# Attention block: ordering of the value-block preparation against the first tile's probability transposes on the tensor engine

A Trainium2 kernel in raw Bass, reviewed for correctness before it was run.

## The reference

~~~python
import numpy as np
import jax
import jax.numpy as jnp
def _softmax(x, axis=-1):
    return jax.nn.softmax(x, axis=axis)
def _gelu(x):
    return jax.nn.gelu(x, approximate=True)
def _silu(x):
    return jax.nn.silu(x)
def _sigmoid(x):
    return jax.nn.sigmoid(x)
def _layernorm(x, axis=-1, eps=1e-05):
    m = jnp.mean(x, axis=axis, keepdims=True)
    v = jnp.var(x, axis=axis, keepdims=True)
    return (x - m) / jnp.sqrt(v + eps)
def _scatter_add(tgt, idx, src, axis=0):
    return tgt.at[idx].add(src)
def _segment_sum(src, seg, n):
    return jax.ops.segment_sum(src, seg, n)
kernel_name = 'mk_xattn_ffn_d2_seqx_r4_8f4743'
def setup_inputs(seed: int=0):
    np.random.seed(seed)
    _w = jnp.asarray
    def _rec_inputs():
        import jax
        import jax.numpy as jnp
        _rk = jax.random.key(seed)
        x = -0.0002928 + 1 * jax.random.normal(jax.random.fold_in(_rk, 1), (4, 1024, 256), jnp.float32)
        _lenS = 1024 - jax.random.randint(jax.random.fold_in(_rk, 7), (4,), 0, max(1, 1024 // 4) + 1, jnp.int32)
        _lenS2 = 77 - jax.random.randint(jax.random.fold_in(_rk, 8), (4,), 0, max(1, 77 // 4) + 1, jnp.int32)
        _ctx_1024P = jax.random.normal(jax.random.fold_in(_rk, 11), (4, 16, 256), jnp.float32)
        _ctx_1024c = jax.random.dirichlet(jax.random.fold_in(_rk, 511), 0.3 * jnp.ones((16,), jnp.float32), (4, 77))
        _ctx_1024t = jnp.einsum('bsk,bkd->bsd', _ctx_1024c, _ctx_1024P)
        _ctx_1024t = _ctx_1024t * jax.lax.rsqrt(jnp.mean(jnp.square(_ctx_1024t)) + 1e-12) * 0.953939
        ctx_1024 = 4.13588e-05 + 0.999923 * (_ctx_1024t + 0.3 * jax.random.normal(jax.random.fold_in(_rk, 611), (4, 77, 256), jnp.float32))
        _validS = jnp.arange(1024)[None, :] < _lenS[:, None]
        _validS2 = jnp.arange(77)[None, :] < _lenS2[:, None]
        _causal = jnp.tril(jnp.ones((1024, 1024), dtype=bool))
        mask_BxSxS2_ik0 = jnp.where(jnp.broadcast_to(_validS2[:, None, :], (4, 1024, 77)), 0, 1).astype(jnp.int32)
        return (x, ctx_1024, mask_BxSxS2_ik0)
    x, ctx_1024, mask_BxSxS2_ik0 = _rec_inputs()
    def _L0_xattn_setup():
        import jax, jax.numpy as jnp
        import numpy as np
        HIDDEN = 256
        NUM_HEADS = 16
        HEAD_DIM = HIDDEN // NUM_HEADS
        SCALE = 1.0 / float(np.sqrt(HEAD_DIM))
        key = jax.random.key(seed)
        ks = jax.random.split(key, 10)
        B, SQ, SKV = (2, 512, 1024)
        init = 0.02
        return {'query_states': jax.random.normal(ks[0], (B, SQ, HIDDEN), dtype=jnp.float32), 'key_value_states': jax.random.normal(ks[1], (B, SKV, HIDDEN), dtype=jnp.float32), 'Wq': jax.random.normal(ks[2], (HIDDEN, HIDDEN), dtype=jnp.float32) * init, 'bq': jnp.zeros((HIDDEN,), dtype=jnp.float32), 'Wk': jax.random.normal(ks[3], (HIDDEN, HIDDEN), dtype=jnp.float32) * init, 'bk': jnp.zeros((HIDDEN,), dtype=jnp.float32), 'Wv': jax.random.normal(ks[4], (HIDDEN, HIDDEN), dtype=jnp.float32) * init, 'bv': jnp.zeros((HIDDEN,), dtype=jnp.float32), 'Wo': jax.random.normal(ks[5], (HIDDEN, HIDDEN), dtype=jnp.float32) * init, 'bo': jnp.zeros((HIDDEN,), dtype=jnp.float32)}
    _L0_xattn_all = _L0_xattn_setup()
    _L0_xattn_in = {k: v for k, v in _L0_xattn_all.items() if k in ('Wq', 'bq', 'Wk', 'bk', 'Wv', 'bv', 'Wo', 'bo')}
    del _L0_xattn_all
    def _L0_ffn_setup():
        import jax, jax.numpy as jnp
        import numpy as np
        B, S, D_MODEL, D_FF = (4, 512, 256, 1024)
        def _quantum_transform(hidden, theta, w_real, w_imag):
            imag = w_imag * jnp.sin(theta + hidden * 0.1)
            quantum_phase = jnp.cos(theta) * w_real + jnp.sin(theta) * w_imag
            return hidden + quantum_phase * imag * 0.1
        key = jax.random.key(seed)
        ks = jax.random.split(key, 8)
        return {'x': jax.random.normal(ks[0], (B, S, D_MODEL), dtype=jnp.float32), 'W1': jax.random.normal(ks[1], (D_MODEL, D_FF), dtype=jnp.float32) * (1.0 / np.sqrt(D_MODEL)), 'b1': jnp.zeros((D_FF,), dtype=jnp.float32), 'quantum_phases': jax.random.normal(ks[2], (D_FF,), dtype=jnp.float32) * (2.0 * np.pi), 'quantum_weights_real': jax.random.normal(ks[3], (D_FF,), dtype=jnp.float32) * 0.1, 'quantum_weights_imag': jax.random.normal(ks[4], (D_FF,), dtype=jnp.float32) * 0.1, 'W2': jax.random.normal(ks[5], (D_FF, D_MODEL), dtype=jnp.float32) * (1.0 / np.sqrt(D_FF)), 'b2': jnp.zeros((D_MODEL,), dtype=jnp.float32)}
    _L0_ffn_all = _L0_ffn_setup()
    _L0_ffn_in = {k: v for k, v in _L0_ffn_all.items() if k in ('W1', 'b1', 'quantum_phases', 'quantum_weights_real', 'quantum_weights_imag', 'W2', 'b2')}
    del _L0_ffn_all
    def _L1_xattn_setup():
        import jax, jax.numpy as jnp
        import numpy as np
        B, NKV, NQ, D, H = (4, 512, 256, 256, 16)
        HD = D // H
        key = jax.random.key(seed)
        ks = jax.random.split(key, 9)
        s = 0.02
        return {'x': jax.random.normal(ks[0], (B, NKV, D), jnp.float32), 'y': jax.random.normal(ks[1], (B, NQ, D), jnp.float32), 'mask': jax.random.randint(ks[2], (B, NQ, NKV), 0, 2, jnp.int32), 'W_kv': jax.random.normal(ks[3], (D, 2 * D), jnp.float32) * s, 'b_kv': jnp.zeros((2 * D,), jnp.float32), 'W_q': jax.random.normal(ks[4], (D, D), jnp.float32) * s, 'b_q': jnp.zeros((D,), jnp.float32), 'W_o': jax.random.normal(ks[5], (D, D), jnp.float32) * s, 'b_o': jnp.zeros((D,), jnp.float32)}
    _L1_xattn_all = _L1_xattn_setup()
    _L1_xattn_in = {k: v for k, v in _L1_xattn_all.items() if k in ('W_kv', 'b_kv', 'W_q', 'b_q', 'W_o', 'b_o')}
    del _L1_xattn_all
    def _L1_ffn_setup():
        import jax, jax.numpy as jnp
        import numpy as np
        BLOCK = 16
        _GRID = jnp.array([0.0, 0.5, 1.0, 1.5, 2.0, 3.0, 4.0, 6.0], dtype=jnp.float32)
        _MID = jnp.array([0.25, 0.75, 1.25, 1.75, 2.5, 3.5, 5.0], dtype=jnp.float32)
        def fp4_quant_dequant(x):
            shape = x.shape
            xb = x.reshape(shape[:-1] + (shape[-1] // BLOCK, BLOCK))
            scale = jnp.max(jnp.abs(xb), axis=-1, keepdims=True) / 6.0
            scale = jnp.maximum(scale, jnp.float32(1e-12))
            xn = xb / scale
            idx = jnp.searchsorted(_MID, jnp.abs(xn))
            q = _GRID[idx] * jnp.sign(xn) * scale
            return q.reshape(shape)
        def fp4_linear(x, w):
            xq = fp4_quant_dequant(x)
            wq = fp4_quant_dequant(w)
            return jnp.einsum('bsk,nk->bsn', xq, wq)
        key = jax.random.key(seed)
        k1, k2, k3, k4 = jax.random.split(key, 4)
        H, I = (256, 704)
        x = jax.random.normal(k1, (4, 1024, H), dtype=jnp.float32)
        w_gate = jax.random.normal(k2, (I, H), dtype=jnp.float32) * 0.02
        w_up = jax.random.normal(k3, (I, H), dtype=jnp.float32) * 0.02
        w_down = jax.random.normal(k4, (H, I), dtype=jnp.float32) * 0.02
        return {'x': x, 'w_gate': w_gate, 'w_up': w_up, 'w_down': w_down}
    _L1_ffn_all = _L1_ffn_setup()
    _L1_ffn_in = {k: v for k, v in _L1_ffn_all.items() if k in ('w_gate', 'w_up', 'w_down')}
    del _L1_ffn_all
    return {'x': x, 'ctx_1024': ctx_1024, 'mask_BxSxS2_ik0': mask_BxSxS2_ik0, 'L0_xattn_Wq': _L0_xattn_in['Wq'], 'L0_xattn_bq': _L0_xattn_in['bq'], 'L0_xattn_Wk': _L0_xattn_in['Wk'], 'L0_xattn_bk': _L0_xattn_in['bk'], 'L0_xattn_Wv': _L0_xattn_in['Wv'], 'L0_xattn_bv': _L0_xattn_in['bv'], 'L0_xattn_Wo': _L0_xattn_in['Wo'], 'L0_xattn_bo': _L0_xattn_in['bo'], 'L0_ffn_W1': _L0_ffn_in['W1'], 'L0_ffn_b1': _L0_ffn_in['b1'], 'L0_ffn_quantum_phases': _L0_ffn_in['quantum_phases'], 'L0_ffn_quantum_weights_real': _L0_ffn_in['quantum_weights_real'], 'L0_ffn_quantum_weights_imag': _L0_ffn_in['quantum_weights_imag'], 'L0_ffn_W2': _L0_ffn_in['W2'], 'L0_ffn_b2': _L0_ffn_in['b2'], 'L1_xattn_W_kv': _L1_xattn_in['W_kv'], 'L1_xattn_b_kv': _L1_xattn_in['b_kv'], 'L1_xattn_W_q': _L1_xattn_in['W_q'], 'L1_xattn_b_q': _L1_xattn_in['b_q'], 'L1_xattn_W_o': _L1_xattn_in['W_o'], 'L1_xattn_b_o': _L1_xattn_in['b_o'], 'L1_ffn_w_gate': _L1_ffn_in['w_gate'], 'L1_ffn_w_up': _L1_ffn_in['w_up'], 'L1_ffn_w_down': _L1_ffn_in['w_down']}
def reference(x, ctx_1024, mask_BxSxS2_ik0, L0_xattn_Wq, L0_xattn_bq, L0_xattn_Wk, L0_xattn_bk, L0_xattn_Wv, L0_xattn_bv, L0_xattn_Wo, L0_xattn_bo, L0_ffn_W1, L0_ffn_b1, L0_ffn_quantum_phases, L0_ffn_quantum_weights_real, L0_ffn_quantum_weights_imag, L0_ffn_W2, L0_ffn_b2, L1_xattn_W_kv, L1_xattn_b_kv, L1_xattn_W_q, L1_xattn_b_q, L1_xattn_W_o, L1_xattn_b_o, L1_ffn_w_gate, L1_ffn_w_up, L1_ffn_w_down):
    import jax
    import jax.numpy as jnp
    def _L0_xattn_ref(query_states, key_value_states, Wq, bq, Wk, bk, Wv, bv, Wo, bo):
        import jax, jax.numpy as jnp
        import numpy as np
        HIDDEN = 256
        NUM_HEADS = 16
        HEAD_DIM = HIDDEN // NUM_HEADS
        SCALE = 1.0 / float(np.sqrt(HEAD_DIM))
        B, SQ, _ = query_states.shape
        _, SKV, _ = key_value_states.shape
        q = query_states @ Wq.T + bq
        k = key_value_states @ Wk.T + bk
        v = key_value_states @ Wv.T + bv
        q = q.reshape(B, SQ, NUM_HEADS, HEAD_DIM).transpose(0, 2, 1, 3) * SCALE
        k = k.reshape(B, SKV, NUM_HEADS, HEAD_DIM).transpose(0, 2, 1, 3)
        v = v.reshape(B, SKV, NUM_HEADS, HEAD_DIM).transpose(0, 2, 1, 3)
        scores = jnp.einsum('bhqd,bhkd->bhqk', q, k)
        attn = jax.nn.softmax(scores, axis=-1)
        ctx = jnp.einsum('bhqk,bhkd->bhqd', attn, v)
        ctx = ctx.transpose(0, 2, 1, 3).reshape(B, SQ, HIDDEN)
        return ctx @ Wo.T + bo
    def _L0_ffn_ref(x, W1, b1, quantum_phases, quantum_weights_real, quantum_weights_imag, W2, b2):
        import jax, jax.numpy as jnp
        import numpy as np
        B, S, D_MODEL, D_FF = (4, 512, 256, 1024)
        def _quantum_transform(hidden, theta, w_real, w_imag):
            imag = w_imag * jnp.sin(theta + hidden * 0.1)
            quantum_phase = jnp.cos(theta) * w_real + jnp.sin(theta) * w_imag
            return hidden + quantum_phase * imag * 0.1
        hidden = jnp.einsum('bsd,df->bsf', x, W1) + b1
        q = _quantum_transform(hidden, quantum_phases, quantum_weights_real, quantum_weights_imag)
        act = jax.nn.relu(q)
        return jnp.einsum('bsf,fd->bsd', act, W2) + b2
    def _L1_xattn_ref(x, y, mask, W_kv, b_kv, W_q, b_q, W_o, b_o):
        import jax, jax.numpy as jnp
        import numpy as np
        B, NKV, NQ, D, H = (4, 512, 256, 256, 16)
        HD = D // H
        b, nkv, _ = x.shape
        nq = y.shape[1]
        kv = x @ W_kv + b_kv
        q = y @ W_q + b_q
        kv = kv.reshape(b, nkv, H, 2 * HD).transpose(0, 2, 1, 3)
        q = q.reshape(b, nq, H, HD).transpose(0, 2, 1, 3)
        k, v = (kv[..., :HD], kv[..., HD:])
        scores = jnp.einsum('bhqd,bhkd->bhqk', q, k) / jnp.sqrt(jnp.float32(HD))
        scores = jnp.where(mask[:, None, :, :] == 0, jnp.float32(-1e+20), scores)
        attn = jax.nn.softmax(scores, axis=-1)
        vals = jnp.einsum('bhqk,bhkd->bhqd', attn, v)
        vals = vals.transpose(0, 2, 1, 3).reshape(b, nq, D)
        return vals @ W_o + b_o
    def _L1_ffn_ref(x, w_gate, w_up, w_down):
        import jax, jax.numpy as jnp
        import numpy as np
        BLOCK = 16
        _GRID = jnp.array([0.0, 0.5, 1.0, 1.5, 2.0, 3.0, 4.0, 6.0], dtype=jnp.float32)
        _MID = jnp.array([0.25, 0.75, 1.25, 1.75, 2.5, 3.5, 5.0], dtype=jnp.float32)
        def fp4_quant_dequant(x):
            shape = x.shape
            xb = x.reshape(shape[:-1] + (shape[-1] // BLOCK, BLOCK))
            scale = jnp.max(jnp.abs(xb), axis=-1, keepdims=True) / 6.0
            scale = jnp.maximum(scale, jnp.float32(1e-12))
            xn = xb / scale
            idx = jnp.searchsorted(_MID, jnp.abs(xn))
            q = _GRID[idx] * jnp.sign(xn) * scale
            return q.reshape(shape)
        def fp4_linear(x, w):
            xq = fp4_quant_dequant(x)
            wq = fp4_quant_dequant(w)
            return jnp.einsum('bsk,nk->bsn', xq, wq)
        gate = fp4_linear(x, w_gate)
        y = fp4_linear(x, w_up)
        h = jax.nn.silu(gate) * y
        return fp4_linear(h, w_down)
    x = x + _L0_xattn_ref(_layernorm(x, axis=-1), ctx_1024, L0_xattn_Wq, L0_xattn_bq, L0_xattn_Wk, L0_xattn_bk, L0_xattn_Wv, L0_xattn_bv, L0_xattn_Wo, L0_xattn_bo)
    x = x + _L0_ffn_ref(_layernorm(x, axis=-1), L0_ffn_W1, L0_ffn_b1, L0_ffn_quantum_phases, L0_ffn_quantum_weights_real, L0_ffn_quantum_weights_imag, L0_ffn_W2, L0_ffn_b2)
    x = x + _L1_xattn_ref(ctx_1024, _layernorm(x, axis=-1), mask_BxSxS2_ik0, L1_xattn_W_kv, L1_xattn_b_kv, L1_xattn_W_q, L1_xattn_b_q, L1_xattn_W_o, L1_xattn_b_o)
    x = x + _L1_ffn_ref(_layernorm(x, axis=-1), L1_ffn_w_gate, L1_ffn_w_up, L1_ffn_w_down)
    return x
_drawn_inputs = setup_inputs
def setup_inputs(seed=0):
    import zlib
    import numpy as np
    out = dict(_drawn_inputs(seed))
    spreads = {'L0_xattn_bq': (0.0, 0.8),
     'L0_xattn_bk': (0.0, 2.0),
     'L0_xattn_bv': (0.0, 0.1),
     'L0_xattn_bo': (0.0, 0.1),
     'L0_ffn_b1': (0.0, 0.1),
     'L0_ffn_b2': (0.0, 0.1),
     'L1_xattn_b_kv': (0.0, 0.314),
     'L1_xattn_b_q': (0.0, 2.0),
     'L1_xattn_b_o': (0.0, 0.1)}
    factors = {'L0_xattn_Wq': 8.0,
     'L0_xattn_Wk': 8.0,
     'L0_ffn_quantum_phases': 8.0,
     'L0_ffn_quantum_weights_real': 35.628,
     'L0_ffn_quantum_weights_imag': 8.0,
     'L1_xattn_W_q': 21.365}
    for name, (base, spread) in spreads.items():
        noise = np.random.default_rng([zlib.crc32(name.encode()), seed]).standard_normal(out[name].shape)
        drawn = base * np.exp(spread * noise) if base else spread * noise
        out[name] = jnp.asarray(drawn.astype(out[name].dtype))
    for name, factor in factors.items():
        out[name] = (out[name] * factor).astype(out[name].dtype)
    return out
~~~

## The kernel before

This version failed with a data race:

~~~text
PsumBankConflict: PSUM bank conflict (core 0): DVE READ(a0_psT0) and the earlier PE WRITE(a0_psT0) both use PSUM bank 3, partitions 0-31, and nothing orders them: the earlier instruction is PE instruction #96 and engine DVE is only synchronized with PE instructions through #78. Two engines may not access one 2048-byte PSUM bank within the same 32-partition quadrant at the same time, reads included and whether or not their bytes overlap (here partitions 0-127 on PE and 0-127 on DVE): the bank is one single-ported RAM per partition and the hardware does not arbitrate. On trn2 the NEFF runs to completion and NRT reports TRAINIUM_NC_ERROR_TYPE_PSUM_COLLISION (NRT_EXEC_COMPLETED_WITH_ERR, code 1004), a colliding read can return corrupted data and a colliding Activation or DVE write is mostly dropped; measured for every pairing of a PE write, an Activation read or write and a DVE read or write in one block, clean across quadrants and across banks. Order the two with a semaphore wait, or put them on different banks. (neuron-cc's scheduler fences such pairs, in a pass concourse does not run; Tile serializes the accesses to each PSUM bank.)
Prior Instruction I-2569 :  PE Matmult out=[dt.float32@a0_psT0_set+384:[[512, 128], [1, 128]]] in=[dt.float32@ident_set:[[128, 128], [1, 128]], dt.float32@a0_shifted_set+384:[[2560, 128], [1, 128]]] start_tensor_calc=True stop_tensor_calc=True is_transpose=True tile_size=(128, 128) tile_position=(0, 0)  update:S[a0_prob_mm]++1
[cut]
~~~

Parts that the change does not touch are left out, as marked.

~~~python
from contextlib import ExitStack
import concourse.bass as bass
from concourse import mybir
P = 128
ALU = mybir.AluOpType
ACT = mybir.ActivationFunctionType
AX = mybir.AxisListType
F32 = mybir.dt.float32
BF16 = mybir.dt.bfloat16
I32 = mybir.dt.int32
F32R = mybir.dt.float32r
B, S, D, KV = 4, 1024, 256, 77
H, HD = 16, 16
FF0, FF1 = 1024, 704
KC = D // P
R = S // P
T = B * R
HK = H * KV
NCH = -(-HK // P)
HKP = NCH * P
CH = [c * P // KV for c in range(NCH)]
NJ = 3
VW = HD + 1
QB = 16
V_SLOTS = [(c, h, max(CH[c], 8 * h), min(CH[c] + NJ, 8 * h + 8)) for c in range(NCH) for h in range(KC)
           if CH[c] < 8 * h + 8 and CH[c] + NJ > 8 * h]
DVE_KEYS = 5
NF1 = -(-FF1 // P)
SCORE_BANKS = [(0, 6), (6, 12), (12, 16)]
EXP_GROUPS = [(0, 4), (4, 8), (8, 10)]
MAGIC = 1.5 * 2.0 ** 23
TWO_PI = 6.283185307179586
PI_IN = 3.1415925
MASKED = -1e20
ATT_FIRST, ATT_LAST, ATT_LOOP_FROM, ATT_LOOP_TO = -3, T + 2, 5, T - 3
GU_COLS = 2 * NF1 * D
W4_COLS = GU_COLS + KC * NF1 * P
W4_PIECES = ATT_LOOP_TO - ATT_LOOP_FROM
PIECE = W4_COLS // W4_PIECES
PB = PIECE // QB
# ... lines 41 to 52 left out
def build(nc, x_in, ctx_in, mask_in, att0_in, att1_in, w1_in, w2_in, w4_in, cols_in, rows_in,
          blockmask_in, headmask_in, ident_in, out):
    with ExitStack() as ctx:
        def sb(name, shape, dt=F32):
            return ctx.enter_context(nc.sbuf_tensor(name, shape, dt))
        def sem(name):
            return ctx.enter_context(nc.semaphore(name))
# ... lines 60 to 79 left out
        def own(stack, name, shape, dt=F32):
            g[name] = stack.enter_context(nc.sbuf_tensor(name, shape, dt))
# ... lines 82 to 99 left out
class Context:
    def __init__(self, nc, sem, g, l, ctx, psK, psVT, psV):
        self.nc, self.g, self.l, self.psK, self.psVT, self.psV = nc, g, l, psK, psVT, psV
        self.k_mm, self.k_high, self.k_low, self.vT_mm, self.vT_ready, self.v_mm, self.vblk_done = (
            sem(f"b{l}_{n}") for n in ("k_mm", "k_high", "k_low", "vT_mm", "vT_ready", "v_mm", "vblk_done"))
        self.bias_mm, self.bias_done, self.wo_high, self.first_keys, self.more_keys = (
            sem(f"b{l}_{n}") for n in ("bias_mm", "bias_done", "wo_high", "first_keys", "more_keys"))
        self.kTs = ctx.enter_context(nc.sbuf_tensor(f"b{l}_kTs", [P, 2, KC, B * KV], F32R))
        self.vT = ctx.enter_context(nc.sbuf_tensor(f"b{l}_vT", [P, KC, B, 3 * KV], F32))
# ... lines 109 to 127 left out
    def value_transposes(self, pe):
        pe.wait_ge(self.vT_ready, KC)
        for n, (c, h, _, _) in enumerate(V_SLOTS):
            if n == 1:
                pe.wait_ge(self.bias_done, 1)
            if n >= 4:
                pe.wait_ge(self.vblk_done, n - 3)
            off = (c * P) % KV
            for b in range(B):
# ... lines 137 to 187 left out
    def values(self, dve):
        nc, l, g = self.nc, self.l, self.g
        vb = g["vblk"][:].rearrange("p b (n w) -> p b n w", w=VW)
        if l == 0:
            nc.vector.tensor_copy(vb[:, :, :, HD:VW],
                                  g["blockmask"][:, :].unsqueeze(1).unsqueeze(3).broadcast_to([P, B, NCH * NJ, 1]))
        for n, (c, h, h0, h1) in enumerate(V_SLOTS):
            dve.wait_ge(self.v_mm, n + 1)
            i0, width, col = c * NJ + h0 - CH[c], h1 - h0, (h0 - 8 * h) * HD
            nc.vector.tensor_tensor(
# ... lines 198 to 200 left out
                g["blockmask"][:, i0:i0 + width].unsqueeze(1).unsqueeze(3).broadcast_to([P, B, width, HD]),
                ALU.mult).then_inc(self.vblk_done, 1)
class Inputs:
    def __init__(self, nc, sem, g, ctx):
# ... lines 205 to 208 left out
        self.ang = ctx.enter_context(nc.sbuf_tensor("ang", [P, 4, 16], F32))
# ... lines 210 to 327 left out
def attention(nc, sem, l, g):
# ... lines 329 to 331 left out
    ROW = 2 * l
    with ExitStack() as ctx:
        def sb(name, shape, dt=F32):
            return ctx.enter_context(nc.sbuf_tensor(f"a{l}_{name}", shape, dt))
        def ps(name, shape, dt=F32):
            return ctx.enter_context(nc.psum_tensor(f"a{l}_{name}", shape, dt))
# ... lines 338 to 367 left out
        FIRST, LAST, LOOP_FROM, LOOP_TO = ATT_FIRST, ATT_LAST, ATT_LOOP_FROM, ATT_LOOP_TO
# ... lines 369 to 371 left out
        def quarters_of(i):
            return {1: (0,), 2: (1,), 3: (2, 3)}.get(i, ()) if l == 0 else ()
        context = Context(nc, sem, g, l, ctx, psS[0:2], psT, (psO, psY, *psT))
        inputs = Inputs(nc, sem, g, ctx) if l == 0 else None
        KEY_STEPS = 12
        with nc.Block() as block:
            @block.vector
            def _(dve):
# ... lines 380 to 442 left out
                    if piece_of(i) is not None:
                        w4_scales(nc, dve, g, piece_of(i), u, 1)
                    if valid(i + 1):
                        wait(dve, q_high, i + 2)
                        for k in range(KC):
                            last = nc.vector.scalar_tensor_tensor(
                                qTs[:, v, 1, k, :], psQ[:, k * P:(k + 1) * P],
                                cols[:, C_BQ + 2 * l + k:C_BQ + 2 * l + k + 1], qTs[:, v, 0, k, :].bitcast(F32),
                                ALU.add, ALU.subtract)
                        last.then_inc(q_low, 1)
                    if piece_of(i) is not None:
                        w4_scales(nc, dve, g, piece_of(i), u, 2)
                    if valid(i + 2):
                        normalise(i + 2, u)
                    if piece_of(i) is not None:
                        w4_scales(nc, dve, g, piece_of(i), u, 3)
                    if valid(i + 3):
                        nc.vector.bn_aggr(mv[:, v, :], st[:, v, :]).then_inc(mv_ready, 1)
                    for n in quarters_of(i):
                        w_low_parts(nc, dve, g, n)
                    if valid(i - 2):
                        residual(i - 2)
                    if piece_of(i) is not None:
                        w4_powers(nc, dve, g, piece_of(i), u)
                nc.vector.memset(shifted[:, 0, HK:HKP], 0.0).then_inc(pad_set, 1)
                nc.vector.memset(shifted[:, 1, HK:HKP], 0.0).then_inc(pad_set, 1)
                def masks(b):
                    part = slice(b * R * KV, (b + 1) * R * KV)
                    if b == 0:
                        dve.wait_ge(g["in_mask"], 16 * B)
                    nc.vector.tensor_scalar(mb[:, part], mask[:, part], 0.0, MASKED, ALU.is_equal, ALU.mult
                                            ).then_inc(mb_set, 1)
                if inputs:
                    inputs.angles(dve)
                step(-3, 1)
                context.key_lows(dve)
                step(-2, 0)
                if inputs:
                    dve.wait_ge(inputs.in_const, 16 * 4)
                context.first_keys_on_vector(dve)
                context.bias_row(dve)
                if l:
                    masks(0)
                step(-1, 1)
                for i in range(0, LAST):
                    step(i, i % 2)
                    if i == 0:
                        context.values(dve)
                    if i == 1:
                        context.projection_low(dve)
                    if i == 4 and inputs:
                        inputs.coefficients(dve)
                    if l and 0 < i < B:
                        masks(i)
            if l == 0:
                @block.sync
                def _(sp):
                    inputs.loads(sp)
                    sp.wait_ge(g["w_split"], 4)
                    sp.dma_start(g["w4"][:], g["w4_in"]).then_inc(g["in_w4"], 16)
            if l:
                @block.sync
                def _(sp):
                    for b in range(B):
                        sp.dma_start(mask[:, b * R * KV:(b + 1) * R * KV],
                                     g["mask_in"][b].rearrange("(p r) k -> p (r k)", r=R)).then_inc(g["in_mask"], 16)
            @block.gpsimd
            def _(pool):
                def step(i, u):
                    t = i + 3
                    if piece_of(i) is not None:
                        w4_scale_up(nc, pool, g, piece_of(i), u)
                    if valid(t):
                        v = 1 - u
                        wait(pool, mv_ready, t + 1)
                        nc.gpsimd.tensor_tensor(rstd[:, v, :], mv[:, v, 1:2], expo[:, 1:2], ALU.add).then_inc(ve_set, 1)
                        wait(pool, ve_set, t + 1)
                        nc.gpsimd.tensor_tensor(rstd[:, v, :], rstd[:, v, :], expo[:, 0:1], ALU.pow
                                                ).then_inc(rstd_ready, 1)
                    if valid(t - 1):
                        wait(pool, xhat_ready, t)
                        if t == 1:
                            pool.wait_ge(context.bias_done, 1)
                        nc.gpsimd.tensor_tensor(x[:, t - 1, :], x[:, t - 1, :], rows[:, ROW, :], ALU.add
                                                ).then_inc(bias_added, 1)
                    if piece_of(i) is not None:
                        w4_rounding(nc, pool, g, piece_of(i), u)
                if inputs:
                    inputs.fill(pool)
                for i in range(FIRST, LAST):
                    step(i, i % 2)
            @block.scalar
            def _(act):
                def step(i, u):
                    v = 1 - u
                    if valid(i + 1):
                        t = i + 1
                        wait(act, xT_mm, t + 1)
                        wait(act, q_mm, t - 1)
                        nc.scalar.copy(xTs[:, v, :], psQ[:, 0:KC * P]).then_inc(xT_copied, 1)
                    if valid(i - 2):
                        t = i - 2
                        wait(act, oT_mm, t + 1)
                        wait(act, y_mm, t - 1)
                        nc.scalar.copy(oTs[:, u, 0, :], psY[:, 0:KC * P]).then_inc(oT_high, 1)
                    for n in quarters_of(i):
                        w_high_parts(nc, act, g, n)
                    for n, (c0, c1) in enumerate(EXP_GROUPS):
                        t = i - 1
                        if valid(t):
                            wait(act, prob_mm, 3 * t + n + 1)
                            if n == 0:
                                wait(act, pv_mm, t - 1)
                            nc.scalar.activation(prob[:, v, c0 * P:c1 * P], psT[(3 * v + n) % 2][:, 0:(c1 - c0) * P],
                                                 ACT.Exp, scale=scale).then_inc(prob_ready, 1)
                        if n == 0 and valid(i + 1):
                            t = i + 1
                            wait(act, q_mm, t + 1)
                            wait(act, score_mm, 3 * (t - 1))
                            for k in range(KC):
                                last = nc.scalar.activation(qTs[:, v, 0, k, :], psQ[:, k * P:(k + 1) * P], ACT.Identity,
                                                            bias=cols[:, C_BQ + 2 * l + k:C_BQ + 2 * l + k + 1])
                            last.then_inc(q_high, 1)
                if inputs:
                    inputs.constants(act)
                    inputs.sines(act)
                    act.wait_ge(inputs.in_const, 16 * 4)
                if l:
                    act.wait_ge(g["in_w1"], 16)
                context.key_copies(act)
                context.first_keys_on_scalar(act)
                for i in range(FIRST, 0):
                    step(i, i % 2)
                context.value_copies(act)
                for i in range(0, LAST):
                    step(i, i % 2)
                    if i == 0:
                        context.projection_high(act)
                    if i < KEY_STEPS:
                        context.later_keys(act, 2 * i)
                        context.later_keys(act, 2 * i + 1)
            @block.tensor
            def _(pe):
                def scores(t, u):
                    wait(pe, q_low, t + 1)
                    if t == 0:
                        pe.wait_ge(context.first_keys, 8)
                    elif t % R == 0:
                        pe.wait_ge(context.more_keys, 8 * (t // R))
                    if l and t % R == 0:
                        pe.wait_ge(mb_set, t // R + 1)
                    for n, (h0, h1) in enumerate(SCORE_BANKS):
                        wait(pe, shifted_ready, 3 * (t - 1) + n + 1)
                        if l:
                            nc.tensor.matmul(psS[n][:, 0:(h1 - h0) * KV].rearrange("p (h k) -> p h k", k=KV), identb[:],
                                             mb[:, t * KV:(t + 1) * KV].unsqueeze(1).broadcast_to([P, h1 - h0, KV]),
                                             start=True, stop=False, skip_group_check=True)
                        for k in range(KC):
                            a, b = max(h0, 8 * k), min(h1, 8 * k + 8)
                            if a < b:
                                for m, (p, r) in enumerate(((1, 0), (0, 1), (0, 0))):
                                    mm = nc.tensor.matmul(psS[n][:, (a - h0) * KV:(b - h0) * KV], qTs[:, u, p, k, :],
                                                          kblk[:, r, t // R, k, (a - 8 * k) * KV:(b - 8 * k) * KV],
                                                          start=(l == 0 and m == 0), stop=(m == 2),
                                                          skip_group_check=True)
                        mm.then_inc(score_mm, 1)
                def transpose_pair(dst, src, done):
                    for k in range(KC):
                        mm = nc.tensor.transpose(dst[:, k * P:(k + 1) * P], src[:, k * P:(k + 1) * P], ident[:])
                    mm.then_inc(done, 1)
                def queries(t, u):
                    if valid(t):
                        wait(pe, xT_copied, t + 1)
                        for h in range(KC):
                            for k in range(KC):
                                mm = nc.tensor.matmul(psQ[:, h * P:(h + 1) * P], wat[:, k, h * P:(h + 1) * P],
                                                      xTs[:, u, k * P:(k + 1) * P],
                                                      start=(k == 0), stop=(k == KC - 1))
                        mm.then_inc(q_mm, 1)
                def attended(t, u):
                    wait(pe, on_ready, t + 1)
                    wait(pe, x_done, t)
                    transpose_pair(psY, on[:, u, :], oT_mm)
                def step(i, u):
                    v = 1 - u
                    if valid(i):
                        scores(i, u)
                    if valid(i + 1):
                        t = i + 1
                        wait(pe, xhat_ready, t + 1)
                        wait(pe, q_low, t)
                        transpose_pair(psQ, xhat[:, v, :], xT_mm)
                    if valid(i - 2) and i != T:
                        attended(i - 2, u)
                    if valid(i - 1):
                        t = i - 1
                        for n, (c0, c1) in enumerate(EXP_GROUPS):
                            if n == 0:
                                wait(pe, pad_set, 2)
                                wait(pe, shifted_ready, 3 * t + 3)
                            wait(pe, prob_ready, 3 * t + n - 1)
                            for c in range(c0, c1):
                                mm = nc.tensor.transpose(psT[(3 * v + n) % 2][:, (c - c0) * P:(c - c0 + 1) * P],
                                                         shifted[:, v, c * P:(c + 1) * P], ident[:])
                            mm.then_inc(prob_mm, 1)
                            if n == 0:
                                queries(i + 1, v)
                    else:
                        queries(i + 1, v)
                    if i == T:
                        attended(i - 2, u)
                    if valid(i - 2):
                        t = i - 2
                        wait(pe, oT_low, t + 1)
                        terms = [(k, a, b) for k in range(KC) for a, b in ((1, 0), (0, 1), (0, 0))]
                        for m, (k, a, b) in enumerate(terms):
                            mm = nc.tensor.matmul(psY[:, 0:D], oTs[:, u, a, k * P:(k + 1) * P], wo[:, b, k, :],
                                                  start=(m == 0), stop=(m == len(terms) - 1))
                        mm.then_inc(y_mm, 1)
                    if valid(i - 1):
                        t = i - 1
                        wait(pe, on_ready, t)
                        if t == 0:
                            pe.wait_ge(context.vblk_done, len(V_SLOTS))
                        for c in range(NCH):
                            for n, (c0, _) in enumerate(EXP_GROUPS):
                                if c == c0:
                                    wait(pe, prob_ready, 3 * t + n + 1)
                            n = min(NJ, H - CH[c])
                            mm = nc.tensor.matmul(psO[:, CH[c] * VW:(CH[c] + n) * VW], prob[:, v, c * P:(c + 1) * P],
                                                  vblk[:, t // R, c * NJ * VW:(c * NJ + n) * VW],
                                                  start=(c == 0), stop=(c == NCH - 1), skip_group_check=True)
                        mm.then_inc(pv_mm, 1)
                if inputs:
                    pe.wait_ge(inputs.in_ctx, 16)
                    pe.wait_ge(inputs.in_wk, 16)
                else:
                    pe.wait_ge(g["in_w1"], 16)
                context.key_products(pe)
                if inputs:
                    pe.wait_ge(inputs.in_cols, 16)
                    pe.wait_ge(inputs.in_const, 16 * 4)
                    pe.wait_ge(inputs.in_w0, 32)
                context.value_products(pe)
                for i in range(FIRST, 0):
                    step(i, i % 2)
                for i in range(0, LAST):
                    step(i, i % 2)
                    if i == 0:
                        context.value_transposes(pe)
def ffn_sine(nc, sem, g):
    x, ident, cols, rows, expo = (g[n] for n in ("x", "ident", "cols", "rows", "expo"))
    w1, w2, coef, thb = g["w1"], g["w2"], g["coef"], g["thb"]
    G = 4
    NG = T // G
    NF = FF0 // P
    N = G * P
    AHEAD = 3
    with ExitStack() as ctx:
        def sb(name, shape, dt=F32):
            return ctx.enter_context(nc.sbuf_tensor(f"s_{name}", shape, dt))
        def ps(name, shape, dt=F32):
            return ctx.enter_context(nc.psum_tensor(f"s_{name}", shape, dt))
        def sm(name):
            return sem(f"s_{name}")
        st = sb("st", [P, G, 6])
        mv = sb("mv", [P, G, 2])
        rstd = sb("rstd", [P, G, 1])
        xTs = sb("xTs", [P, 2, 2, KC, N], F32R)
        pre = sb("pre", [P, 2, N])
        hid = sb("hid", [P, 4, 2, N], F32R)
        arg = sb("arg", [P, 4, N])
        turn = sb("turn", [P, 2, N])
        sine = sb("sine", [P, 2, N])
        old_w = g["wat"][0][:].rearrange("p k n -> p (k n)")
        xhat = old_w[:, 0:G * D].rearrange("p (q n) -> p q n", q=G)
        full = old_w[:, G * D:G * D + 2 * N].rearrange("p (u n) -> p u n", u=2)
        psH = [ps(f"psH{n}", [P, N]) for n in range(4)]
        psY = [ps(f"psY{n}", [P, 2, D]) for n in range(2)]
        psX = [ps(f"psX{n}", [P, G, P]) for n in range(KC)]
        st_set, mv_ready, ve_set, rstd_ready, xhat_ready, bias_added, xT_mm, xT_high, xT_low = (sm(n) for n in (
            "st_set", "mv_ready", "ve_set", "rstd_ready", "xhat_ready", "bias_added", "xT_mm", "xT_high", "xT_low"))
        h_mm, arg_ready, turn_set, red_ready, sine_ready, pre_ready, hid_full, hid_low, hid_used, x_done = (
            sm(n) for n in ("h_mm", "arg_ready", "turn_set", "red_ready", "sine_ready", "pre_ready", "hid_full",
                            "hid_low", "hid_used", "x_done"))
        FIRST, LAST, LOOP_FROM, LOOP_TO = -2, NG + 1, 2, NG - 2
        def at(s, f):
            return s + f // NF, f % NF
        with nc.Block() as block:
            @block.vector
            def _(dve):
                def residual(s):
                    wait(dve, hid_used, NF * (s + 1))
                    wait(dve, bias_added, G * (s + 1))
                    for b in range(2):
                        xs = x[:, bass.ds(s * G + 2 * b, 2), :]
                        nc.vector.tensor_tensor(xs, xs, psY[b][:], ALU.add).then_inc(x_done, 1)
                def normalise(s, q):
                    t = s * G + q
                    wait(dve, rstd_ready, t + 1)
                    wait(dve, xT_mm, s)
                    nc.vector.tensor_scalar(xhat[:, q, :], x[:, t, :], mv[:, q, 0:1], rstd[:, q, :],
                                            ALU.subtract, ALU.mult).then_inc(xhat_ready, 1)
                def step(s, u):
                    for f in range(NF):
                        s1, f1 = at(s, f + 1)
                        if valid(s1, NG):
                            n = NF * s1 + f1
                            wait(dve, sine_ready, n + 1)
                            wait(dve, hid_full, n - 1)
                            nc.vector.scalar_tensor_tensor(pre[:, f1 % 2, :], sine[:, f1 % 2, :],
                                                           coef[:, f1:f1 + 1], psH[f1 % 4][:], ALU.mult, ALU.add
                                                           ).then_inc(pre_ready, 1)
                        if f == 0 and valid(s - 1, NG):
                            residual(s - 1)
                        q = f - (NF - G)
                        if q >= 0 and valid(s + 2, NG):
                            t = (s + 2) * G + q
                            nc.vector.bn_stats(st[:, q, :], x[:, t, :]).then_inc(st_set, 1)
                            wait(dve, st_set, t + 1)
                        s2, f2 = at(s, f + AHEAD)
                        if valid(s2, NG):
                            n = NF * s2 + f2
                            wait(dve, arg_ready, n + 1)
                            a, k = arg[:, f2 % 4, :], turn[:, f2 % 2, :]
                            nc.vector.tensor_scalar(k, a, MAGIC, MAGIC, ALU.add, ALU.subtract).then_inc(turn_set, 1)
                            wait(dve, turn_set, n + 1)
                            nc.vector.tensor_tensor(a, a, k, ALU.subtract).then_inc(red_ready, 1)
                        if f == 2 and valid(s + 1, NG):
                            for k in range(KC):
                                wait(dve, xT_high, KC * (s + 1) + k + 1)
                                nc.vector.tensor_tensor(xTs[:, 1 - u, 1, k, :], psX[k][:].rearrange("p q n -> p (q n)"),
                                                        xTs[:, 1 - u, 0, k, :].bitcast(F32), ALU.subtract
                                                        ).then_inc(xT_low, 1)
                        if q >= 0 and valid(s + 2, NG):
                            nc.vector.bn_aggr(mv[:, q, :], st[:, q, :]).then_inc(mv_ready, 1)
                        if q >= 1 and valid(s + 2, NG):
                            normalise(s + 2, q - 1)
                        if f == 0 and valid(s + 1, NG):
                            normalise(s + 1, G - 1)
                run_steps(step, FIRST, LAST, LOOP_FROM)
            @block.gpsimd
            def _(pool):
                def step(s, u):
                    for f in range(NF):
                        if valid(s, NG):
                            wait(pool, hid_full, NF * s + f + 1)
                            nc.gpsimd.tensor_tensor(hid[:, f % 4, 1, :], full[:, f % 2, :],
                                                    hid[:, f % 4, 0, :].bitcast(F32), ALU.subtract
                                                    ).then_inc(hid_low, 1)
                        q = f - (NF - G)
                        if q >= 0 and valid(s + 2, NG):
                            t = (s + 2) * G + q
                            wait(pool, mv_ready, t + 1)
                            nc.gpsimd.tensor_tensor(rstd[:, q, :], mv[:, q, 1:2], expo[:, 1:2], ALU.add).then_inc(ve_set, 1)
                            wait(pool, ve_set, t + 1)
                            nc.gpsimd.tensor_tensor(rstd[:, q, :], rstd[:, q, :], expo[:, 0:1], ALU.pow
                                                    ).then_inc(rstd_ready, 1)
                        if q < 0 and valid(s + 1, NG):
                            t = (s + 1) * G + f
                            wait(pool, xhat_ready, t + 1)
                            nc.gpsimd.tensor_tensor(x[:, t, :], x[:, t, :], rows[:, 1, :], ALU.add
                                                    ).then_inc(bias_added, 1)
                run_steps(step, FIRST, LAST, LOOP_FROM)
            @block.scalar
            def _(act):
                def step(s, u):
                    for f in range(NF):
                        s1, f1 = at(s, f + 1)
                        if valid(s1, NG):
                            n = NF * s1 + f1
                            wait(act, red_ready, n + 1)
                            wait(act, pre_ready, n - 1)
                            nc.scalar.activation(sine[:, f1 % 2, :], arg[:, f1 % 4, :], ACT.Sin, scale=2.0 * PI_IN
                                                 ).then_inc(sine_ready, 1)
                        if valid(s, NG):
                            n = NF * s + f
                            wait(act, pre_ready, n + 1)
                            wait(act, hid_used, n - 3)
                            wait(act, hid_low, n - 1)
                            b1 = cols[:, C_B1 + f:C_B1 + f + 1]
                            nc.scalar.activation(hid[:, f % 4, 0, :], pre[:, f % 2, :], ACT.Relu, bias=b1)
                            nc.scalar.activation(full[:, f % 2, :], pre[:, f % 2, :], ACT.Relu, bias=b1
                                                 ).then_inc(hid_full, 1)
                        if f == 2 and valid(s + 1, NG):
                            wait(act, xT_mm, s + 2)
                            for k in range(KC):
                                nc.scalar.copy(xTs[:, 1 - u, 0, k, :], psX[k][:].rearrange("p q n -> p (q n)")
                                               ).then_inc(xT_high, 1)
                        s2, f2 = at(s, f + AHEAD)
                        if valid(s2, NG):
                            n = NF * s2 + f2
                            wait(act, h_mm, n + 1)
                            wait(act, sine_ready, n - 3)
                            nc.scalar.activation(arg[:, f2 % 4, :], psH[f2 % 4][:], ACT.Identity,
                                                 bias=thb[:, f2:f2 + 1], scale=0.1 / TWO_PI).then_inc(arg_ready, 1)
                run_steps(step, FIRST, LAST, LOOP_FROM)
            @block.tensor
            def _(pe):
                PARTS = ((1, 0), (0, 1), (0, 0))
                def step(s, u):
                    for f in range(NF):
                        s2, f2 = at(s, f + AHEAD)
                        if valid(s2, NG):
                            n = NF * s2 + f2
                            if f2 == 0:
                                wait(pe, xT_low, KC * (s2 + 1))
                            wait(pe, pre_ready, n - 3)
                            terms = [(k, a, b) for k in range(KC) for a, b in PARTS]
                            for m, (k, a, b) in enumerate(terms):
                                mm = nc.tensor.matmul(psH[f2 % 4][:], w1[:, a, k, f2 * P:(f2 + 1) * P],
                                                      xTs[:, u if f + AHEAD < NF else 1 - u, b, k, :],
                                                      start=(m == 0), stop=(m == len(terms) - 1))
                            mm.then_inc(h_mm, 1)
                        s0, f0 = at(s, f - 1)
                        if valid(s0, NG):
                            wait(pe, hid_low, NF * s0 + f0 + 1)
                            for q in range(G):
                                if f0 == 0 and q % 2 == 0:
                                    wait(pe, x_done, 2 * (s0 - 1) + q // 2 + 1)
                                for a, b in PARTS:
                                    mm = nc.tensor.matmul(psY[q // 2][:, q % 2, :],
                                                          hid[:, f0 % 4, a, q * P:(q + 1) * P], w2[:, b, f0, :],
                                                          start=(f0 == 0 and q % 2 == 0 and (a, b) == PARTS[0]),
# ... lines 867 to 876 left out
def ffn_fp4(nc, sem, g):
    x, ident, expo, w4, wgu, wdT, out = (g[n] for n in ("x", "ident", "expo", "w4", "wgu", "wdT", "out"))
    NX, NH = D // QB, FF1 // QB
    OUT_TILES = 4
    SG = 4
    NG = T // SG
    KICK = 1.5 * 2.0 ** 22
    SEGMENTS = ((0, 512), (512, 1024), (1024, 2 * FF1))
    HTA = 4
    with ExitStack() as ctx:
        def sb(name, shape, dt=F32):
            return ctx.enter_context(nc.sbuf_tensor(f"f_{name}", shape, dt))
        def ps(name, shape, dt=F32):
            return ctx.enter_context(nc.psum_tensor(f"f_{name}", shape, dt))
# ... lines 891 to 929 left out
        FIRST, LAST = -10, T + 3
# ... lines 931 to 942 left out
        LOWS = 2 * 2 * KC
# ... lines 944 to 948 left out
        with nc.Block() as block:
# ... lines 950 to 1115 left out
            def _(act):
                LOWER = 1.0 - 2.0 ** -22
# ... lines 1118 to 1172 left out
                for i in range(FIRST, LAST):
                    step(i)
                    if i == -5:
                        for n in range(LOWS, len(groups)):
                            weight_copy(n)
            @block.tensor
            def _(pe):
                TERMS = [(k, a, b) for k in range(KC) for a, b in ((1, 0), (0, 1), (0, 0))]
                def products(u, segment):
                    n0, n1 = SEGMENTS[segment]
                    for n, (k, a, b) in enumerate(TERMS):
                        mm = nc.tensor.matmul(psGU[:, n0:n1], xTs[:, u, a, k * P:(k + 1) * P], wgu[:, b, k, n0:n1],
                                              start=(n == 0), stop=(n == len(TERMS) - 1))
                    return mm
                def step(i):
# ... lines 1188 to 1229 left out
                for n, (parts, _, _) in enumerate(groups):
# ... lines 1231 to 1234 left out
                    mm.then_inc(w_mm, 1)
                wait(pe, w_copied, len(groups))
                wait(pe, w_low, LOWS)
                for i in range(FIRST, LAST):
# ... lines 1239 to 1247 left out
def kernel(x, ctx_1024, mask_BxSxS2_ik0, L0_xattn_Wq, L0_xattn_bq, L0_xattn_Wk, L0_xattn_bk, L0_xattn_Wv, L0_xattn_bv,
# ... lines 1249 to 1290 left out
    for name, a in arrays.items():
        a = np.ascontiguousarray(a)
        feeds[f"in_{name}"] = a
        args.append(nc.dram_tensor(f"in_{name}", a.shape, mybir.dt.from_np(a.dtype), kind="ExternalInput").ap())
    args.append(nc.dram_tensor("out_x", (B, S, D), F32, kind="ExternalOutput").ap())
# ... lines 1296 to 1299 left out
~~~

## The change

The value blocks are built through four PSUM banks, `(psO, psY, *psT)`, which the main attention loop also uses for its probability transposes, attended outputs and projections. The change makes the tensor engine wait for all value blocks before tile 0's first probability transpose, rather than before tile 0's probability-value product. One wait then covers both the reuse of the `psT` banks and the later read of `vblk`.

~~~diff
--- before.py
+++ after.py
@@ -639,8 +639,10 @@
                         for n, (c0, c1) in enumerate(EXP_GROUPS):
                             if n == 0:
                                 wait(pe, pad_set, 2)
                                 wait(pe, shifted_ready, 3 * t + 3)
+                                if t == 0:
+                                    pe.wait_ge(context.vblk_done, len(V_SLOTS))
                             wait(pe, prob_ready, 3 * t + n - 1)
                             for c in range(c0, c1):
                                 mm = nc.tensor.transpose(psT[(3 * v + n) % 2][:, (c - c0) * P:(c - c0 + 1) * P],
                                                          shifted[:, v, c * P:(c + 1) * P], ident[:])
@@ -661,10 +663,8 @@
                         mm.then_inc(y_mm, 1)
                     if valid(i - 1):
                         t = i - 1
                         wait(pe, on_ready, t)
-                        if t == 0:
-                            pe.wait_ge(context.vblk_done, len(V_SLOTS))
                         for c in range(NCH):
                             for n, (c0, _) in enumerate(EXP_GROUPS):
                                 if c == c0:
                                     wait(pe, prob_ready, 3 * t + n + 1)
~~~

## The check

The check is the build for the chip, then a run in the instruction-level simulator with its race detector on. The run must end, and the outputs must be finite and agree with the reference within bounds. The ways it can end:

A. it passes
B. a data race: two accesses to the same memory (SBUF, PSUM or DRAM) that nothing orders, a PSUM bank conflict among them
C. a semaphore race: a wait that different increments can meet, or an increment or clear that is not ordered with a wait and can change what the wait sees
D. deadlock or hang: instructions wait on each other for ever, whether the build finds the cycle, the simulator stops, or the run times out
E. NaN or inf turns up in an output or on the way
F. wrong values: finite, but they differ from the reference by more than the check allows
G. a read of memory that was never written or still holds another tile's data, or an access out of bounds
H. the build refuses the kernel: no space, an operand or instruction that the hardware rules do not allow, or a check of the builder such as low-precision accumulation
I. the chip stops the program with an error

## The review, before the run

**The reported conflict.** `Context` receives `psV = (psO, psY, *psT)`. With `CH` = 0,1,3,4,6,8,9,11,13,14, `V_SLOTS` has 5 entries for h=0 and 6 for h=1, so 11 in all. The guard `vblk_done, n - 3` fits a ring of four banks. Slots 2, 6 and 10 then land on `psT[0]`, 3 and 7 on `psT[1]`, 0, 4 and 8 on `psO`, and 1, 5 and 9 on `psY`.

The message agrees. Up to instruction #96, step 1 on PE issues 12 score matmuls, 2 `psQ` transposes and 4 probability transposes, 18 in total. Instruction #96 less 18 is #78, the last value transpose. The late DVE read is therefore slot 10. When PE leaves `value_transposes` it knows only `vblk_done >= 7`, so slots 7 to 10 may still be unread.

**`psT` banks after the change.** The first PE write to `psT` after the value transposes is in step 1, where t=0, v=0, n=0. The new `pe.wait_ge(context.vblk_done, len(V_SLOTS))` stands before it. Each DVE slot read carries `.then_inc(self.vblk_done, 1)`, so 11 means that all bank reads have finished. Group n=1 into `psT[1]` follows in PE order. ACT's exp reads follow `prob_mm`, so they are ordered after the DVE reads too. The PSUM page of the Trainium skill says that two engines in one bank and quadrant collide, reads included. The wait covers the whole bank, not just matching bytes.

**`psO` and `psY`.** Their first main-loop writes are the PV product in step 1 and `attended(0)` in step 2. Both come after the new wait in PE order. Slot 1's reuse of the bias bank has its own `bias_done` wait.

**The removed wait.** The PV product reads `vblk`, written by DVE. Old and new waits both sit under `valid(i - 1)` with `t == 0`, in the same PE step, and the new one is earlier. The data dependency is kept. Later tiles only reread `vblk`.

**Deadlock.** PE now stalls before tile 0's prob transposes and `queries(2)`. DVE runs `step(0)`, `context.values`, then `step(1)`. `values` waits only for `v_mm` 1 to 11, all issued by PE before step 1.
- DVE `step(0)` needs `q_high` 2, hence `q_mm` 2, which comes from `queries(1)` in PE step 0.
- `normalise(2)` needs Pool work from step -1.
- The old run reached DVE's slot 10 without needing any PE work past #78.

Nothing that produces `vblk_done` depends on what PE now holds back. Layer 1 has the same order; its `masks(1)` comes after `values`.

**Steady-state `psT` ring.** Group 3t+n uses bank (3v+n)%2. Its previous reader is group 3t+n-2, and `wait(pe, prob_ready, 3 * t + n - 1)` is exactly that count. Safe.

**Other PSUM reuse.** `psO` is guarded by `on_ready, t`. `psY` is guarded by `on_ready`, `x_done` and `oT_low`. `psQ` is guarded by `xT_copied` and `q_low`. `psS` is guarded by `shifted_ready`. All are unchanged.

**Semaphores.** In the lines shown, only the DVE slot loop increments `vblk_done`, 11 times per layer. Each `Context` makes its own semaphore named with `l`. Every wait on it is a lower bound and nothing clears it.

**Shapes and numerics.** No operand, dtype or address changes. `off` is at most 76, and 76+128=204 fits the 231 columns of `vT`. The pad of `shifted` is set to zero and guarded by `pad_set`.

**Least trusted place.** The old run stopped at layer 0, tile 0. Its result says nothing about the rest of this block, layer 1 or the two feed-forward blocks, and large parts of these are left out. The exact `psV` index is also inferred from the ring depth and the message. A second race further on, or an FP4 threshold flip, cannot be excluded from these lines.

Chances: A 0.85, B 0.06, C 0.01, D 0.02, E 0.01, F 0.03, G 0.01, H 0.005, I 0.005.

Forecast: A

## The result

The version deadlocked.

~~~text
DeadlockException: Deadlock detected!
simulate(): machine quiescent with 10 timeline(s) still parked — deadlock:
  core 0 I-1429: parked on SemWait { wait: SyncWait { sync_type: semaphore, id: 140, ant_name: Some("a0_oT_high"), wait_mode: sem_ge_imm, wait_value: Some(31), wait_reg: None }, receive_overhead_ns: 7 }
  core 0 I-1431: parked on DeviceAcquire { device: Engine { engine: DVE, component: WAIT_STAGE }, role: OTHER, parts: DeviceParts { mask: 65535, mode: 0 } }
  core 0 I-2431: parked on SemWait { wait: SyncWait { sync_type: semaphore, id: 139, ant_name: Some("a0_oT_mm"), wait_mode: sem_ge_imm, wait_value: Some(31), wait_reg: None }, receive_overhead_ns: 4 }
  core 0 I-4552: parked on DeviceAcquire { device: Engine { engine: PE, component: WAIT_STAGE }, role: OTHER, parts: DeviceParts { mask: 65535, mode: 0 } }
  core 0 I-4552: parked on SemWait { wait: SyncWait { sync_type: semaphore, id: 133, ant_name: Some("a0_prob_ready"), wait_mode: sem_ge_imm, wait_value: Some(94), wait_reg: None }, receive_overhead_ns: 29 }
  core 0 I-4553: parked on DeviceAcquire { device: Engine { engine: PE, component: WAIT_STAGE }, role: OTHER, parts: DeviceParts { mask: 65535, mode: 0 } }
  core 0 I-4555: parked on DeviceAcquire { device: Engine { engine: PE, component: WAIT_STAGE }, role: OTHER, parts: DeviceParts { mask: 65535, mode: 0 } }
  core 0 I-4602: parked on SemWait { wait: SyncWait { sync_type: semaphore, id: 97, ant_name: Some("barrier_Pool_Activation_PE_DVE_SP_release"), wait_mode: sem_ge_imm, wait_value: Some(1), wait_reg: None }, receive_overhead_ns: 0 }
  core 0 I-4604: parked on SemWait { wait: SyncWait { sync_type: semaphore, id: 96, ant_name: Some("barrier_Pool_Activation_PE_DVE_SP_gather"), wait_mode: sem_ge_imm, wait_value: Some(4), wait_reg: None }, receive_overhead_ns: 8 }
  Core 0: ACT waits for PE, PE waits for ACT.
  Core 0: ACT is stuck at I-2431 (EventSemaphore, just before kernel.py:547): a0_oT_mm (Sem139) is 30 and must be >= 31. PE I-4557 (Matmult, kernel.py:611) would add 1, but comes 4 instructions after I-4552, where PE is stuck; 1 more instruction would add to it.
  Core 0: PE is stuck at I-4552 (Matmult, kernel.py:647): a0_prob_ready (Sem133) is 93 and must be >= 94. ACT I-2435 (Activation, kernel.py:556) would add 1, but comes 3 instructions after I-2431, where ACT is stuck; 2 more instructions would add to it.
[cut]
~~~

## The repair

A later version passed the same check. Against the failing version:

~~~diff
--- before.py
+++ after.py
@@ -527,48 +527,51 @@
                                                 ).then_inc(bias_added, 1)
                     if piece_of(i) is not None:
                         w4_rounding(nc, pool, g, piece_of(i), u)
                 if inputs:
                     inputs.fill(pool)
                 for i in range(FIRST, LAST):
                     step(i, i % 2)
             @block.scalar
             def _(act):
+                def attended_high(t, u):
+                    wait(act, oT_mm, t + 1)
+                    wait(act, y_mm, t - 1)
+                    nc.scalar.copy(oTs[:, u, 0, :], psY[:, 0:KC * P]).then_inc(oT_high, 1)
                 def step(i, u):
                     v = 1 - u
                     if valid(i + 1):
                         t = i + 1
                         wait(act, xT_mm, t + 1)
                         wait(act, q_mm, t - 1)
                         nc.scalar.copy(xTs[:, v, :], psQ[:, 0:KC * P]).then_inc(xT_copied, 1)
-                    if valid(i - 2):
-                        t = i - 2
-                        wait(act, oT_mm, t + 1)
-                        wait(act, y_mm, t - 1)
-                        nc.scalar.copy(oTs[:, u, 0, :], psY[:, 0:KC * P]).then_inc(oT_high, 1)
+                    if valid(i - 2) and i != T:
+                        attended_high(i - 2, u)
                     for n in quarters_of(i):
                         w_high_parts(nc, act, g, n)
                     for n, (c0, c1) in enumerate(EXP_GROUPS):
                         t = i - 1
                         if valid(t):
                             wait(act, prob_mm, 3 * t + n + 1)
                             if n == 0:
                                 wait(act, pv_mm, t - 1)
                             nc.scalar.activation(prob[:, v, c0 * P:c1 * P], psT[(3 * v + n) % 2][:, 0:(c1 - c0) * P],
                                                  ACT.Exp, scale=scale).then_inc(prob_ready, 1)
                         if n == 0 and valid(i + 1):
                             t = i + 1
                             wait(act, q_mm, t + 1)
                             wait(act, score_mm, 3 * (t - 1))
                             for k in range(KC):
                                 last = nc.scalar.activation(qTs[:, v, 0, k, :], psQ[:, k * P:(k + 1) * P], ACT.Identity,
                                                             bias=cols[:, C_BQ + 2 * l + k:C_BQ + 2 * l + k + 1])
                             last.then_inc(q_high, 1)
+                    if i == T:
+                        attended_high(i - 2, u)
                 if inputs:
                     inputs.constants(act)
                     inputs.sines(act)
                     act.wait_ge(inputs.in_const, 16 * 4)
                 if l:
                     act.wait_ge(g["in_w1"], 16)
                 context.key_copies(act)
                 context.first_keys_on_scalar(act)
                 for i in range(FIRST, 0):
~~~

## Which parts matter

Each of these was run through the same check:

- only the part of the repair at lines 536 to 536 (from `def step(i, u):`) of the failing version: deadlocked, as before
- the repair without its part at lines 543 to 547 (from `if valid(i - 2):`) of the failing version: deadlocked, as before
- the repair without its part at lines 566 to 566 (from `if inputs:`) of the failing version: deadlocked, as before

## Why

The fault is a difference in order between PE and ACT in one trip of the attention loop, `i == T`. Here T = B·R = 4·8 = 32, and the loop runs to `ATT_LAST - 1` = 33, so this trip exists.

**PE order at i = 32.** `if valid(i - 2) and i != T: attended(i - 2, u)` is skipped. The three probability groups of tile t = 31 come first, each under `wait(pe, prob_ready, 3 * t + n - 1)`, which gives 92, 93 and 94. Only after them does `if i == T: attended(i - 2, u)` transpose tile 30 and raise `oT_mm` to 31.

**ACT order at i = 32.** `if valid(i - 2):` has no exception for T. ACT first executes `wait(act, oT_mm, t + 1)` with t = 30, so it needs 31. The exponentials of tile 31, which raise `prob_ready`, come later in the same step.

**How they block each other.** Tiles 0 to 30 have left `prob_ready` at 31·3 = 93. PE passes groups 0 and 1 and stops at group 2, which needs 94. Increment 94 is ACT's first exponential of tile 31, behind ACT's `oT_mm` wait. `oT_mm` is 30 from tiles 0 to 29. Increment 31 is PE's `attended(30)`, behind group 2. These are the tool's numbers: `a0_oT_mm (Sem139) is 30 and must be >= 31` and `a0_prob_ready (Sem133) is 93 and must be >= 94`. DVE's wait for `a0_oT_high` 31 follows from ACT's stop: the copy that gives that increment stands after ACT's wait, with only the `y_mm` wait between them.

PE's wait cannot simply be dropped. With v = 1, groups 0 and 2 both use `psT[1]`, so group 2 must wait until ACT has read group 0. In trips with i < T, PE runs `attended` before the probability groups, which matches ACT. At i = 33 there are no groups left.

**The reviewed change.** Moving the `vblk_done` wait did not create this. The crossed orders stand in unchanged lines, and the earlier run stopped at a DVE read that conflicts with PE instruction #96, which stands in step 1, long before this trip. The tool no longer names the bank conflict, and the repaired version, which keeps the moved wait, passed.

**The repair.** It moves ACT's wait and copy for i = T behind the exponentials, as on PE. ACT's first exponential of tile 31 needs `prob_mm` 94, which PE's group 0 gives. That brings `prob_ready` to 94, PE finishes group 2 and runs `attended(30)`, and ACT then meets `oT_mm` 31. This removes the cycle; no check is silenced.

The runs of parts fit this:
- The helper `attended_high` alone changes no order, and that run deadlocked.
- Without the part at lines 543 to 547, the early wait remains, and that run deadlocked.
- Without the part at line 566, the copy of tile 30 is skipped and not made later, and that run deadlocked too. By the code, PE would then stop at `wait(pe, oT_low, t + 1)` in step 32, while ACT in step 33 waits for an `oT_mm` that PE gives only in its own step 33. The message of that run is not printed, so this path is a reading of the code.

Layer 1 is built by the same function and should have stopped in the same way, but the failing run did not reach it. Restoring PE's `attended` to its usual place at i = T is another possible cure, not run.

## On a chip

On a chip this would hang as well: each engine waits for an increment that stands behind the other's wait. This rests on the code and on the Trainium skill's TensorE page, which says that ACT's queue is strict FIFO and that PE's matmuls stay in program order, with only weight loads pulled ahead; no chip run is shown.

## The review in hindsight

The review went wrong where it closed the ring: "Group 3t+n uses bank (3v+n)%2. Its previous reader is group 3t+n-2, and `wait(pe, prob_ready, 3 * t + n - 1)` is exactly that count. Safe." The count is right for bank reuse, but it was not asked whether ACT can always reach that increment. The same gap is in "All are unchanged", which treats untouched lines as sound although the one run shown had stopped around tile 0 of layer 0.

The deadlock section asked only whether `vblk_done` could be produced around the first steps. That conclusion held, and the trace of the bank conflict and its cure was also right.

The printed PE step has two marks: `and i != T` and a second `if i == T: attended(i - 2, u)`. The printed ACT step has neither. Writing both engines' sequences for i = 32 side by side, with 93 and 30 as starting counts, gives the cycle before any run.

The review did name the unproven rest of the block as the least trusted place, but the risks it named there were a second race and an FP4 threshold flip, and it gave D only 0.02.

## What to carry to other kernels

When one engine's step has a special case for a boundary trip, look for the same case in every engine that exchanges semaphores with it, and write the waits and increments of that trip side by side with their numbers. A wait that is exactly right for bank reuse can still deadlock if its producer stands behind a wait on something the waiter does later. After a fix for an early stop, trace the loop's last trips as new code, since the earlier run never executed them.
